# A change to a kernel

A Trainium2 kernel in raw Bass. Each change is traced through the code before it is run; then its result is given, and at the end why.

## The inputs

The reference program's inputs, by name, type and shape:

~~~text
x: float32 [6250, 128]
src: int32 [100000]
dst: int32 [100000]
edge_attr_128: float32 [100000, 128]
edge_type_8: int32 [100000]
L0_gnn_W: float32 [128, 128]
L0_gnn_b: float32 [128]
L0_gnn_We: float32 [128, 128]
L0_gnn_be: float32 [128]
L1_gnn_q_w: float32 [128, 128]
L1_gnn_q_b: float32 [128]
L1_gnn_k_w: float32 [128, 128]
L1_gnn_v_w: float32 [128, 128]
L1_gnn_out_w: float32 [128, 128]
L1_gnn_out_b: float32 [128]
L1_gnn_g1: float32 [128]
L1_gnn_b1: float32 [128]
L1_gnn_lin1_w: float32 [512, 128]
L1_gnn_lin1_b: float32 [512]
L1_gnn_lin2_w: float32 [128, 512]
L1_gnn_lin2_b: float32 [128]
L1_gnn_g2: float32 [128]
L1_gnn_b2: float32 [128]
L2_gnn_W1: float32 [8, 128, 256]
L2_gnn_root1: float32 [128, 256]
L2_gnn_b1: float32 [256]
L2_gnn_W2: float32 [8, 256, 128]
L2_gnn_root2: float32 [256, 128]
L2_gnn_b2: float32 [128]
L3_gnn_Wq: float32 [128, 128]
L3_gnn_bq: float32 [128]
L3_gnn_Wk: float32 [128, 128]
L3_gnn_bk: float32 [128]
L3_gnn_Wv: float32 [128, 128]
L3_gnn_bv: float32 [128]
L3_gnn_Wskip: float32 [128, 128]
L3_gnn_bskip: float32 [128]
L3_gnn_Wgate: float32 [256, 128]
L3_gnn_Wfuse: float32 [128, 128]
~~~

## The kernel

This version passes the check below. Parts that the changes do not touch are left out, as marked.

~~~python
from contextlib import ExitStack
import concourse.bass as bass
from concourse import mybir
P = 128
D = 128
N = 6250
E = 100000
NW = 50
NP = NW * P
REST = N - (N // P) * P
LASTW = N // P
T = 832
# ... lines 13 to 16 left out
HS = 8
S = 16
# ... lines 19 to 32 left out
        self.eng, self.sem, self.n = eng, sem, 0
# ... lines 34 to 50 left out
def windows_of(nc, g, engine, first, count=4, at=TA, top=NW - 1):
# ... lines 52 to 64 left out
class Stage:
# ... lines 66 to 71 left out
    def sb(self, name, shape, dt=F32):
        return self.ctx.enter_context(self.nc.sbuf_tensor(f"{self.name}_{name}", shape, dt))
    def ps(self, name, shape=(P, 512), dt=F32):
        return self.ctx.enter_context(self.nc.psum_tensor(f"{self.name}_{name}", list(shape), dt))
def survey(nc, g, sem, a):
# ... lines 77 to 79 left out
    with Stage(nc, "sv") as st:
# ... lines 81 to 87 left out
        first = st.sb("first", [P, NW + 1])
# ... lines 89 to 99 left out
        pf, ps = st.ps("pf"), st.ps("ps")
# ... lines 101 to 240 left out
def tables(nc, g, sem, a, early, scratch):
# ... lines 242 to 252 left out
    with Stage(nc, "tb") as st:
# ... lines 254 to 263 left out
        ps = st.ps("ps")
# ... lines 265 to 461 left out
def sort_edges(nc, g, sem, src, dst, etype, attr):
    LO, HI = P, NW
    S = 4
    with Stage(nc, "so") as st:
# ... lines 466 to 471 left out
        before = st.sb("before", [EP, EP])
        pay_s, idx_s = st.sb("pay_s", [EP, S, 4], I32), st.sb("idx_s", [EP, S], I32)
        frow = st.sb("frow", [EP, S, D])
        ps, pb = st.ps("ps"), st.ps("pb")
        pld, numbered, counted, mm, placed, staged, passed, out = (
# ... lines 477 to 480 left out
        with nc.Block() as block:
# ... lines 482 to 502 left out
            def _(dve):
                with dve.If(dve.value_load(g.unsorted[0:1, 0:1], min_val=0, max_val=E) > 0):
# ... lines 505 to 511 left out
                    for turn in range(2):
# ... lines 513 to 522 left out
                        first = c.n
# ... lines 524 to 535 left out
                        first = c.n
# ... lines 537 to 545 left out
                        nc.vector.tensor_copy(posi[:, :], pos[:, :]).then_inc(numbered, 1)
# ... lines 547 to 549 left out
                    nc.vector.tensor_copy(posi[:, :].unsqueeze(2), pay[:, :, 3:4]).then_inc(numbered, 1)
# ... lines 551 to 559 left out
            def _(pool):
                with pool.If(pool.value_load(g.unsorted[0:1, 0:1], min_val=0, max_val=E) > 0):
                    nc.gpsimd.iota(pay[:, :, 3:4], [[1, EC], [0, 1]], base=0, channel_multiplier=EC).then_inc(staged, 1)
                    def stage(i, s):
                        nc.gpsimd.tensor_copy(idx_s[:, s:s + 1], posi[:, bass.ds(i * S + s, 1)]).then_inc(staged, 1)
                    for turn in range(2):
                        pool.wait_ge(numbered, turn + 1)
# ... lines 567 to 581 left out
                    pool.wait_ge(numbered, 3)
# ... lines 583 to 593 left out
class Nodes:
    def __init__(self, nc, g, sem, st, name, weights, biases, transposed, scale, queries):
        self.nc, self.g, self.queries, self.scale = nc, g, queries, scale
        self.weights, self.biases, self.transposed = weights, biases, transposed
# ... lines 598 to 603 left out
        (self.ld, self.ready, self.squared, self.rooted, self.scaled, self.normed, self.turned, self.moved, self.projected,
         self.biased, self.queried, self.stored, self.h_kept, self.x_kept, self.dv) = (
            sem(f"{name}_{k}") for k in ("ld", "ready", "squared", "rooted", "scaled", "normed", "turned", "moved",
# ... lines 607 to 614 left out
    def load(self, sp):
        for k in range(3):
            sp.dma_start(self.w[:, k * D:(k + 1) * D], self.weights[k]).then_inc(self.ld, 16)
# ... lines 618 to 660 left out
    def scales(self, dve, k):
        nc = self.nc
        dve.wait_ge(self.rooted, k + 1)
        nc.vector.reciprocal(self.rstd[:, :], self.rstd[:, :]).then_inc(self.scaled, 1)
        dve.wait_ge(self.scaled, 2 * k + 1)
        nc.vector.tensor_tensor(self.shift[:, :], self.less[:, :], self.rstd[:, :], ALU.mult).then_inc(self.scaled, 1)
    def norm(self, act, k, first=False):
        v = self.window(mybir.EngineType.Activation, k)
        act.wait_ge(self.scaled, 2 * k + 2)
# ... lines 670 to 677 left out
    def move(self, act, k):
        act.wait_ge(self.turned, k + 1)
        self.nc.scalar.copy(self.ht[:, :], self.pt[:, 0:D]).then_inc(self.moved, 1)
    def project(self, pe, k, first=False):
# ... lines 682 to 687 left out
    def add_bias(self, dve, k, first=False):
# ... lines 689 to 696 left out
def gather_nodes(nc, g, sem, name, table, index, coef, weights, biases, scale, queries):
    R = 32
    G = 4
    B = 6
    V = 4
    with Stage(nc, name) as st:
        rows = st.sb("rows", [P, R, D])
        sel = st.sb("sel", [P, V, G, P])
        ps = [st.ps(f"ps{b}") for b in range(B)]
        nodes = Nodes(nc, g, sem, st, name, weights, biases, False, scale, queries)
        gathered = [sem(f"{name}_g{r}") for r in range(R // G)]
        sel_made, summed, added = sem(name + "_sel"), sem(name + "_summed"), sem(name + "_added")
        with nc.Block() as block:
            @block.gpsimd
            def _(pool):
                for t in range(MOST):
                    n = t // G
                    if t >= R and t % G == 0:
                        pool.wait_ge(summed, t - R + G)
# ... lines 716 to 730 left out
            def _(act):
                act.wait_ge(nodes.ready, 1)
                for k in range(NW):
                    act.wait_ge(added, min(S * (k + 3) + 12, T))
# ... lines 735 to 738 left out
            def _(pe):
                pe.wait_ge(nodes.ready, 1)
                for t in range(T):
# ... lines 742 to 746 left out
                    if t % 2 == 0 and t >= B:
                        pe.wait_ge(added, t - B + 2)
                    nc.tensor.matmul(ps[t % B][:, 0:D], sel[:, n % V, t % G, :], rows[:, t % R, :],
                                     start=True, stop=True).then_inc(summed, 1)
# ... lines 751 to 758 left out
            def _(dve):
                windows = []
                def make_sel(n):
                    if n >= V:
                        dve.wait_ge(summed, G * (n - V + 1))
                    for s in range(G):
                        t = n * G + s
                        ins = nc.vector.tensor_scalar(sel[:, n % V, s, :], g.iota[:, :], g.dloc[:, t:t + 1],
                                                      coef[:, t:t + 1], ALU.is_equal, ALU.mult)
                    ins.then_inc(sel_made, 1)
                def add(t):
# ... lines 770 to 772 left out
                    if t % 2 == 0:
                        dve.wait_ge(summed, t + 2)
                    if t >= 1:
                        dve.wait_ge(added, t)
                    nc.vector.tensor_tensor(x, x, ps[t % B][:, 0:D], ALU.add).then_inc(added, 1)
# ... lines 778 to 793 left out
def gather_first(nc, g, sem, a, queries, own):
    R = 16
    G = 4
    B = 4
# ... lines 798 to 802 left out
    DVE_, ACT_, SP_ = mybir.EngineType.DVE, mybir.EngineType.Activation, mybir.EngineType.SP
    with Stage(nc, "l0e") as st:
        rows = st.sb("rows", [P, R, 2 * D])
        sel = st.sb("sel", [P, 2, G, P])
        narrow = st.sb("narrow", [P, 2, P, G], BF16)
        numbers, dloc16 = st.sb("numbers", [P, P, G], BF16), st.sb("dloc16", [P, T], BF16)
# ... lines 809 to 811 left out
        deg, both, part, more, has = (st.sb("deg", [P, 1]), st.sb("both", [P, 2]), st.sb("part", [P, 2]), st.sb("more", [P, 1]),
                                      st.sb("has", [P, 1]))
# ... lines 814 to 820 left out
        ps = [st.ps(f"ps{b}") for b in range(B)]
# ... lines 822 to 838 left out
        with nc.Block() as block:
            @block.gpsimd
            def _(pool):
                for t in range(T):
                    if t >= R and t % G == 0:
                        pool.wait_ge(summed, t - R + G)
# ... lines 845 to 847 left out
            def _(sp):
# ... lines 849 to 863 left out
                def steps(features):
                    def rows_of(i):
                        first = windows_of(nc, g, SP_, R * i, R, 0, E - P)
# ... lines 867 to 897 left out
            def _(act):
                def widen(n, b):
                    act.wait_ge(chosen, n + 1)
                    reach(act, summed, G * (n - 1))
                    nc.scalar.copy(sel[:, b, :, :], narrow[:, b, :, :].rearrange("p n t -> p t n")).then_inc(widened, 1)
# ... lines 903 to 915 left out
                def move_sums(k):
                    act.wait_ge(turned0, k + 1)
                    reach(act, multiplied0, k)
                    nc.scalar.copy(zt[:, :, :].rearrange("p k f -> p (k f)"), pzt[:, 0:2 * D]).then_inc(moved0, 1)
# ... lines 920 to 933 left out
                def norm(k):
                    v = window_of(nc, g, ACT_, k)
                    act.wait_ge(scaled, 2 * k + 2)
# ... lines 937 to 940 left out
                def move(k):
# ... lines 942 to 944 left out
                    nc.scalar.copy(ht[:, :], ph[:, 0:D]).then_inc(moved, 1)
# ... lines 946 to 977 left out
            def _(pe):
                def tile(i, r):
# ... lines 980 to 985 left out
                    nc.tensor.matmul(ps[r % B][:, 2 * D:W0], sel[:, r // G % 2, r % G, :], of_rel[:, r // G % 2, r % G, :],
                                     start=True, stop=True).then_inc(summed, 1)
# ... lines 988 to 1035 left out
            def _(dve):
                c = Chain(dve, dv)
                def add(t, s, w):
                    dve.wait_ge(summed, t + 1)
                    reach(dve, added, t)
                    one = acc[:, bass.ds(w * W0, W0)]
                    nc.vector.tensor_tensor(one, one, ps[s][:, 0:W0], ALU.add).then_inc(added, 1)
                def choose(n, b):
# ... lines 1044 to 1048 left out
                    nc.vector.tensor_tensor(
                        of_rel[:, b, :, :], g.rel[:, bass.ds(G * n, G)].unsqueeze(2).broadcast_to([P, G, RELS]),
                        g.iota[:, 0:RELS].unsqueeze(1).broadcast_to([P, G, RELS]), ALU.is_equal).then_inc(chosen, 1)
# ... lines 1052 to 1083 left out
                def scales(k):
                    dve.wait_ge(rooted, k + 1)
                    nc.vector.reciprocal(rstd[:, :], rstd[:, :]).then_inc(scaled, 1)
                    dve.wait_ge(scaled, 2 * k + 1)
                    nc.vector.tensor_tensor(shift[:, :], less[:, :], rstd[:, :], ALU.mult).then_inc(scaled, 1)
# ... lines 1089 to 1123 left out
                nc.vector.tensor_copy(numbers[:, :, :], g.iota[:, :].unsqueeze(2).broadcast_to([P, P, G]))
# ... lines 1125 to 1148 left out
def after_first(nc, g, sem):
    W0 = 2 * D + RELS
    acc3 = g.acc0[:, :].rearrange("p (w f) -> p w f", f=W0)
    with Stage(nc, "l0b") as st:
        pc = st.ps("pc")
# ... lines 1154 to 1172 left out
def attention_edges(nc, g, sem, name, heads, queries, first, acc, aw):
    HD = D // heads
    G = 4
    GS = S // G
    R = 48
    RG = R // G
    V = 4
    own = 2 * heads if first else heads
    with Stage(nc, name) as st:
# ... lines 1182 to 1185 left out
        sel = st.sb("sel", [P, V, G, P])
        ve = st.sb("ve", [P, V, G, aw])
        prod = st.sb("prod", [P, 2, G, D])
        mask = st.sb("mask", [P, 2, 4, P], BF16)
        ends = st.sb("ends", [HS, 2, 2, S])
        scores = st.sb("scores", [P, 2, S * HS])
        both = st.sb("both", [P, 2 * P])
        spread_sb = st.sb("spread", [P, 2, S])
        over = st.sb("over", [HS, T + 1])
        back = st.sb("back", [HS, S])
        mine = st.sb("mine", [P, 2, S])
        carry = st.sb("carry", [P, 2])
        join = st.sb("join", [P, 2, P])
        top = st.sb("top", [P, P])
        low = st.sb("low", [P, P])
        ex = st.sb("ex", [P, P])
        mf = st.sb("mf", [P, P])
        weights = st.sb("weights", [P, 2, 2, S, HS])
        fall = st.sb("fall", [HS, 1])
        alpha = st.sb("alpha", [HS, 1])
        diag = st.sb("diag", [HS, 2 * HS])
        factor = st.sb("factor", [P, 2 * HS])
# ... lines 1208 to 1214 stand in the diff
        (set_up, selt_made, widened, looked, used, reduced, sel_made, scores_turned, scanned, spread, summarised, carried,
         handed, picked, picked_sum, joined, topped, fell, shifted, firsts, expd, alphad, diagd, ex_turned, alpha_spread,
         factored, scaled, weighted, beside, summed, added, taken) = (
            sem(f"{name}_{k}") for k in (
# ... lines 1219 to 1224 stand in the diff
            @block.gpsimd
            def _(pool):
                for t in range(MOST):
                    n = t // G
                    if t >= R and t % G == 0:
                        pool.wait_ge(weighted, n - RG + 1)
                    pool.indirect_dma_start(rows[:, t % R, :], None, g.pair_d,
                                            bass.IndirectOffsetOnAxis(g.src_i[:, t:t + 1], 0)).then_inc(gathered[n % RG], 16)
            @block.sync
            def _(sp):
                for s in range(NS):
# ... lines 1236 to 1240 left out
                    if s >= 2:
                        sp.wait_ge(fell, s - 1)
                        if first:
# ... lines 1244 to 1246 left out
                    sp.dma_start(ends[:, b, :, :], view(g.ends_d.tensor, s * S, [[0, HS], [TA, 2], [1, S]])) \
                        .then_inc(mask_in[b], 16)
            @block.tensor
            def _(pe):
                held = {}
                def look_up(n):
                    if n % GS == 0:
                        held["ws"] = windows_of(nc, g, mybir.EngineType.PE, n * G, S)
                    ws = held["ws"][n % GS * G:n % GS * G + G]
                    pe.wait_ge(widened, n // GS + 1)
                    if n >= 2:
                        pe.wait_ge(used, n - 1)
                    for i in range(G):
                        mm = nc.tensor.matmul(pq[n % 2][:, i * D:(i + 1) * D], wide[:, n // GS % 2, n % GS * G + i, :],
                                              queries[:, bass.ds(ws[i] * D, D)], start=True, stop=True)
                    mm.then_inc(looked, 1)
                def turn_scores(b):
# ... lines 1264 to 1270 stand in the diff
                    pe.wait_ge(spread, b + 1)
                    if b >= 1:
                        pe.wait_ge(carried, 2 * b)
                    nc.tensor.matmul(pb[0:HS, P:P + 2 * S], g.by_head[:, :], spread_sb[:, :, :].rearrange("p k s -> p (k s)"),
                                     start=True, stop=True).then_inc(summarised, 1)
                def hand_back(b):
                    pe.wait_ge(carried, 2 * b + 2)
                    if b >= 1:
                        pe.wait_ge(picked, b)
                    nc.tensor.matmul(pb[:, 160:160 + S], g.of_head[:, :], over[:, b * S:(b + 1) * S], start=True, stop=True)
                    nc.tensor.matmul(pb[:, 160 + S:160 + 2 * S], g.of_head[:, :], back[:, :],
# ... lines 1282 to 1287 stand in the diff
                        mm = nc.tensor.transpose(px[:, 1, :, :].rearrange("p s h -> p (s h)"), mf[:, :], g.ident[:, :])
                    mm.then_inc(ex_turned, 1)
                def spread_alpha(b):
                    pe.wait_ge(diagd, b + 1)
                    if b >= 1:
                        pe.wait_ge(factored, b)
                    nc.tensor.matmul(pb[:, 192:192 + 2 * HS], g.ones[0:HS, :], diag[:, :],
                                     start=True, stop=True).then_inc(alpha_spread, 1)
                def sum_up(t):
                    n = t // G
                    if t % G == 0:
                        pe.wait_ge(weighted, n + 1)
                        pe.wait_ge(beside, n + 1)
                        pe.wait_ge(sel_made, n + 1)
                    if t >= 6 and t % 2 == 0:
                        pe.wait_ge(added, t - 4)
                    nc.tensor.matmul(slot(t), sel[:, n % V, t % G, :], ve[:, n % V, t % G, :],
                                     start=True, stop=True).then_inc(summed, 1)
# ... lines 1306 to 1308 left out
                for s in range(NS + 2):
# ... lines 1310 to 1313 left out
                    if s < NS:
                        look_up(GS * s + 2)
# ... lines 1316 to 1320 left out
                    if s < NS:
                        look_up(GS * s + 3)
# ... lines 1323 to 1325 left out
                    if s < NS - 1:
                        look_up(GS * s + 4)
                        look_up(GS * s + 5)
# ... lines 1329 to 1337 left out
            def _(act):
                def widen(s):
                    act.wait_ge(selt_made, s + 1)
                    if s >= 2:
                        act.wait_ge(looked, GS * (s - 1))
                    nc.scalar.copy(wide[:, s % 2, :, :], selt[:, s % 2, :, :]).then_inc(widened, 1)
                def exps(b):
                    act.wait_ge(fell, b + 1)
                    if b >= 1:
                        act.wait_ge(diagd, b)
                    nc.scalar.activation(alpha[:, :], fall[:, :], ACT.Exp).then_inc(alphad, 1)
                    act.wait_ge(shifted, b + 1)
                    if b >= 1:
                        act.wait_ge(ex_turned, b)
                    nc.scalar.activation(ex[:, :], low[:, :], ACT.Exp).then_inc(expd, 1)
                    act.wait_ge(alphad, b + 1)
                    if b >= 1:
                        act.wait_ge(alpha_spread, b)
                    nc.scalar.activation(diag[:, 0:HS], g.ident[0:HS, 0:HS], ACT.Copy, scale=alpha[:, 0:1]).then_inc(diagd, 1)
                def take_weights(b):
                    act.wait_ge(ex_turned, b + 1)
                    if b >= 2:
                        act.wait_ge(weighted, GS * (b - 1))
                        act.wait_ge(beside, GS * (b - 1))
                    kinds = 2 if first else 1
                    nc.scalar.copy(weights[:, b % 2, 0:kinds, :, :], px[:, 0:kinds, :, :]).then_inc(taken, 1)
                def put_beside(n):
                    b = n // GS
                    act.wait_ge(taken, b + 1)
                    if n >= V:
                        act.wait_ge(summed, G * (n - V + 1))
                    k = n % GS * G
                    if first:
                        ins = nc.scalar.copy(ve[:, n % V, :, D:].rearrange("p i (k h) -> p i k h", k=2),
                                             weights[:, b % 2, :, k:k + G, :].rearrange("p k i h -> p i k h"))
                    else:
                        ins = nc.scalar.copy(ve[:, n % V, :, D:], weights[:, b % 2, 0, k:k + G, 0:heads])
                    ins.then_inc(beside, 1)
                act.wait_ge(set_up, 1)
                widen(0)
                widen(1)
                for b in range(NS):
                    if b + 2 < NS:
                        widen(b + 2)
                    exps(b)
                    take_weights(b)
                    for j in range(GS):
                        put_beside(GS * b + j)
            @block.vector
            def _(dve):
                windows = {}
                def make_selt(s):
                    dve.wait_ge(local_in[s % 2], 16 * (s // 2 + 1))
                    if s >= 2:
                        dve.wait_ge(widened, s - 1)
                    nc.vector.tensor_scalar(selt[:, s % 2, :, :].rearrange("p s e -> p (s e)"), local[:, s % 2, :],
                                            g.tile_f[:, 0:1], None, ALU.is_equal).then_inc(selt_made, 1)
# ... lines 1395 to 1401 stand in the diff
                    r = n % RG * G
                    dve.wait_ge(gathered[n % RG], 16 * (G * (n // RG) + min(G, MOST - n * G)))
                    dve.wait_ge(looked, n + 1)
                    if n >= 2:
                        dve.wait_ge(reduced, n - 1)
                    nc.vector.tensor_tensor(prod[:, n % 2, :, :], pq[n % 2][:, :].rearrange("p (s f) -> p s f", f=D),
                                            rows[:, r:r + G, D:], ALU.mult).then_inc(used, 1)
                def reduce(n):
                    s, j = n // GS, n % GS
# ... lines 1411 to 1413 left out
                    to = scores[:, s % 2, j * G * HS:(j + 1) * G * HS].rearrange("p (s h) -> p s h", h=HS)[:, :, 0:heads]
                    nc.vector.tensor_reduce(to, prod[:, n % 2, :, :].rearrange("p s (h d) -> p s h d", h=heads),
                                            X, ALU.add).then_inc(reduced, 1)
                def scan_forward(b):
# ... lines 1418 to 1421 left out
                    nc.vector.tensor_tensor_scan(both[:, 0:P], mask[:, b % 2, 0, :], pb[:, 0:P], FAR,
                                                 ALU.add, ALU.max).then_inc(scanned, 1)
                def scan_back(b):
                    nc.vector.tensor_tensor_scan(both[:, 2 * P - 1:P - 1:-1], mask[:, b % 2, 1, ::-1], pb[:, P - 1::-1], FAR,
                                                 ALU.add, ALU.max).then_inc(scanned, 1)
                def spread_ends(b):
# ... lines 1428 to 1430 left out
                    nc.vector.tensor_tensor(spread_sb[:, :, :], g.by_tile[:, :].unsqueeze(1).broadcast_to([P, 2, S]),
                                            both[:, P - 1:P + 1].unsqueeze(2).broadcast_to([P, 2, S]),
                                            ALU.mult).then_inc(spread, 1)
                def scan_carries(b):
# ... lines 1435 to 1438 left out
                    nc.vector.tensor_tensor_scan(over[:, b * S + 1:(b + 1) * S + 1], ends[:, b % 2, 0, :], pb[0:HS, P:P + S],
                                                 over[:, b * S:b * S + 1], ALU.add, ALU.max).then_inc(carried, 1)
                    nc.vector.tensor_tensor_scan(back[:, S - 2::-1], ends[:, b % 2, 1, S - 1:0:-1],
                                                 pb[0:HS, P + 2 * S - 1:P + S:-1], FAR, ALU.add, ALU.max).then_inc(carried, 1)
                def pick(b):
# ... lines 1444 to 1446 left out
                    nc.vector.tensor_tensor(mine[:, :, :], pb[:, 160:160 + 2 * S].rearrange("p (k s) -> p k s", k=2),
                                            g.by_tile[:, :].unsqueeze(1).broadcast_to([P, 2, S]), ALU.mult).then_inc(picked, 1)
# ... lines 1449 to 1460 left out
                def take_top(b):
                    dve.wait_ge(joined, 2 * b + 2)
                    if b >= 1:
                        dve.wait_ge(shifted, b)
                        dve.wait_ge(fell, b)
                        if first:
                            dve.wait_ge(firsts, b)
                    nc.vector.tensor_tensor(top[:, :], join[:, 0, :], join[:, 1, :], ALU.max).then_inc(topped, 1)
                def shift(b):
                    dve.wait_ge(topped, b + 1)
                    if b >= 1:
                        dve.wait_ge(alphad, b)
                        dve.wait_ge(expd, b)
                        if first:
                            dve.wait_ge(ex_turned, b)
                    nc.vector.scalar_tensor_tensor(fall[:, :], mask[0:HS, b % 2, 2, 0:1], over[:, b * S:b * S + 1],
                                                   top[0:HS, 0:1], ALU.add, ALU.subtract).then_inc(fell, 1)
                    nc.vector.tensor_tensor(low[:, :], pb[:, 0:P], top[:, :], ALU.subtract).then_inc(shifted, 1)
                    if first:
                        nc.vector.scalar_tensor_tensor(mf[:, :], mask[:, b % 2, 0, :], -1.0, top[:, :],
# ... lines 1481 to 1487 stand in the diff
                                            ALU.mult, ALU.add).then_inc(factored, 1)
                def scale_lead(b):
                    ws = windows_of(nc, g, mybir.EngineType.DVE, b * S)
                    windows.update({b * S + i: ws[i] for i in range(G)})
                    dve.wait_ge(factored, b + 1)
                    if b >= 1:
                        dve.wait_ge(added, S * b)
                    part = acc[:, bass.ds(ws[0] * aw, D)].rearrange("p (h d) -> p h d", h=heads)
                    nc.vector.tensor_tensor(part, part, factor[:, 0:heads].unsqueeze(2).broadcast_to([P, heads, HD]),
                                            ALU.mult).then_inc(scaled, 1)
                    part = acc[:, bass.ds(ws[0] * aw + D, own)]
                    nc.vector.tensor_tensor(part, part, factor[:, 0:own], ALU.mult).then_inc(scaled, 1)
                def weigh(n):
                    k, r = n % GS * G, n % RG * G
                    dve.wait_ge(taken, n // GS + 1)
                    if n >= V:
# ... lines 1504 to 1510 stand in the diff
                        ws = windows_of(nc, g, mybir.EngineType.DVE, t)
                        windows.update({t + i: ws[i] for i in range(G)})
                    w = windows.pop(t)
                    dve.wait_ge(summed, t // 2 * 2 + 2)
                    if t % S == 0:
                        dve.wait_ge(scaled, 2 * (t // S) + 2)
                    if t >= 1:
# ... lines 1518 to 1529 stand in the diff
                    if has_a:
                        product(GS * s)
                    if has_b:
                        scan_forward(b)
                    if has_z:
                        add(S * z + 8)
                    if has_b:
                        scan_back(b)
                    if has_z:
                        add(S * z + 9)
                    if has_a:
                        reduce(GS * s)
                    if has_b:
                        spread_ends(b)
                        make_sel(GS * b)
# ... lines 1545 to 1548 left out
                    if has_a:
                        product(GS * s + 1)
                    if has_z:
                        add(S * z + 11)
                    if has_b:
                        scan_carries(b)
                        make_sel(GS * b + 1)
                    if has_a:
                        reduce(GS * s + 1)
                    if has_z:
                        add(S * z + 12)
                    if has_a:
                        product(GS * s + 2)
# ... lines 1562 to 1565 left out
                    if has_b:
                        pick_sum(b)
                        make_sel(GS * b + 2)
                    if has_a:
                        reduce(GS * s + 2)
# ... lines 1571 to 1574 left out
                    if has_a:
                        product(GS * s + 3)
# ... lines 1577 to 1580 left out
                    if has_b:
                        shift(b)
                        make_sel(GS * b + 3)
                    if has_a:
                        reduce(GS * s + 3)
                    if has_b:
                        make_factor(b)
                        weigh(GS * b)
                        scale_lead(b)
                        weigh(GS * b + 1)
                        add(S * b)
                    if has_b:
                        add(S * b + 1)
                        weigh(GS * b + 2)
                        add(S * b + 2)
                        weigh(GS * b + 3)
                        for k in range(3, 8):
                            add(S * b + k)
def layer1(nc, g, sem, a, queries, own):
# ... lines 1600 to 1602 left out
    G = 4
# ... lines 1604 to 1608 left out
    with Stage(nc, "l1") as st:
        with Stage(nc, "l1acc") as sacc:
# ... lines 1611 to 1615 left out
            with Stage(nc, "l1d") as sd:
# ... lines 1617 to 1629 left out
                ps = [sd.ps(f"ps{b}") for b in range(8)]
                pt, po, pw = ps[0:2], ps[2:4], ps[4:7]
                pz, pf = ps[0:RZ], ps[RZ:8]
# ... lines 1633 to 1635 left out
                (dv, ready, expd, coefs, weighted, summed, wt, wc, turned, moved, mixed, taken, spread, rooted, scaled,
                 x1_ready, hidden, biased, leaked, fused, added, last_scaled, normed, back, left) = (
                    sem("l1d_" + k) for k in (
                        "dv", "ready", "exp", "coefs", "weighted", "summed", "wt", "wc", "turned", "moved", "mixed",
# ... lines 1640 to 1652 left out
                with nc.Block() as block:
# ... lines 1654 to 1671 left out
                    def _(pool):
                        pool.wait_ge(coefs, 1)
                        for k in range(NG):
                            lo, hi = of_group(k)
                            pool.wait_ge(v_in[part_of(k)], 16)
                            nc.gpsimd.tensor_tensor(by_head(v3, lo, hi), by_head(v3, lo, hi), per_head(own3, lo, hi),
                                                    ALU.mult).then_inc(weighted, 1)
                    @block.scalar
                    def _(act):
# ... lines 1681 to 1685 left out
                        nc.scalar.copy(ow[:, :], pw[0][:, 0:D]).then_inc(wc, 1)
                        for k in range(NG):
# ... lines 1688 to 1690 left out
                            nc.scalar.copy(zt[:, k % 2, 0:cols(k)[1]], pt[k % 2][:, 0:cols(k)[1]]).then_inc(moved, 1)
                        act.wait_ge(wt, 2)
                        nc.scalar.copy(w1[:, :, :].rearrange("p k f -> p (k f)"), pw[1][:, :]).then_inc(wc, 1)
                        act.wait_ge(wt, 3)
                        nc.scalar.copy(w2[:, :, :].rearrange("p k f -> p (k f)"), pw[2][:, :]).then_inc(wc, 1)
# ... lines 1696 to 1713 left out
                    def _(pe):
                        pe.wait_ge(ob_in, 32)
                        nc.tensor.transpose(pw[0][:, 0:D], oraw[:, :], g.ident[:, :]).then_inc(wt, 1)
                        def turn(k):
                            lo, hi = of_group(k)
                            pe.wait_ge(summed, k + 1)
# ... lines 1720 to 1724 left out
                        def mix(k):
                            pe.wait_ge(moved, k + 1)
                            if k >= 2:
                                pe.wait_ge(taken, k - 1)
# ... lines 1729 to 1751 left out
                        def narrow(i):
                            if i >= 2:
                                pe.wait_ge(added, i - 1)
# ... lines 1755 to 1761 left out
                        pe.wait_ge(taken, NG)
# ... lines 1763 to 1778 left out
                    def _(dve):
# ... lines 1780 to 1799 left out
                        def add_own(k):
                            lo, hi = of_group(k)
                            dve.wait_ge(dv, at[k])
                            dve.wait_ge(weighted, k + 1)
                            nc.vector.tensor_tensor(acc3[:, lo:hi, 0:D], acc3[:, lo:hi, 0:D], v3[:, lo:hi, :],
                                                    ALU.add).then_inc(summed, 1)
                        def leave(k):
                            dve.wait_ge(mixed, k + 1)
                            dve.wait_ge(h_in[part_of(k)], 16)
                            nc.vector.scalar_tensor_tensor(yt[:, cols(k)[0]], po[k % 2][:, 0:cols(k)[1]], ob[:, 0:1],
                                                           yt[:, cols(k)[0]], ALU.add, ALU.add).then_inc(taken, 1)
                        def count(part, k, lo, hi, sem_, need):
                            dve.wait_ge(sem_, need)
                            ins = nc.vector.bn_stats(part[:, k, :], yt[:, lo:min(hi, N)])
                            ins.then_inc(dv, 1)
# ... lines 1815 to 1840 left out
                        def widen_in(i):
                            if i >= 3:
                                dve.wait_ge(added, i - 2)
# ... lines 1844 to 1851 left out
                        def add_in(i):
                            dve.wait_ge(fused, i + 1)
                            dve.wait_ge(x1_ready, i + 1)
                            nc.vector.scalar_tensor_tensor(yt[:, i * CH:(i + 1) * CH], pf[i % 2][:, 0:CH], vec[:, 2:3],
                                                           x1[:, i % 3, :], ALU.add, ALU.add).then_inc(added, 1)
# ... lines 1857 to 1874 left out
def gather_relations(nc, g, sem, name, table, index, width, acc, a):
    R = 16
    G = 4
    B = 5
    LAG = 3
    K3 = 3 * RELS
    with Stage(nc, name) as st:
        rows = st.sb("rows", [P, R, width])
        sel = st.sb("sel", [P, 2, G, P])
# ... lines 1884 to 1888 left out
        ps = [st.ps(f"ps{b}") for b in range(B)]
# ... lines 1890 to 1897 left out
        dv, split, selt_made, counted, marked, weighed, coef_made, sel_made, summed, added = (
            sem(f"{name}_{k}") for k in ("dv", "split", "selt", "counted", "marked", "weighed", "coef", "sel", "summed",
                                         "added"))
        ld, picked, turned, moved, rooted, mult, taken, biased, rtaken = (
            sem(f"{name}_{k}") for k in ("ld", "picked", "turned", "moved", "rooted", "mult", "taken", "biased", "rtaken"))
        stored = [sem(f"{name}_stored{b}") for b in range(2)]
        with nc.Block() as block:
            @block.gpsimd
            def _(pool):
                for t in range(MOST):
                    if t >= R and t % G == 0:
                        pool.wait_ge(summed, t - R + G)
# ... lines 1910 to 1912 left out
            def _(sp):
                def store(k):
                    v = window_of(nc, g, mybir.EngineType.SP, k)
                    sp.wait_ge(taken, 2 * k + 2)
# ... lines 1917 to 1935 left out
            def _(act):
                for k in range(NW):
                    v = window_of(nc, g, mybir.EngineType.Activation, k)
                    act.wait_ge(added, tiles_before(k))
# ... lines 1940 to 1945 left out
                    nc.scalar.copy(ht[:, k % 2, :], pt[:, 0:HID]).then_inc(moved, 1)
                    if k >= 2:
                        act.wait_ge(stored[k % 2], 16 * (k // 2))
                    for b in range(2):
                        act.wait_ge(mult, 2 * k + b + 1)
                        nc.scalar.copy(msg[:, k % 2, b * 512:(b + 1) * 512], pm[:, :]).then_inc(taken, 1)
            @block.tensor
            def _(pe):
# ... lines 1954 to 1978 left out
                def multiply(k, b):
                    pe.wait_ge(taken, 2 * k + b)
# ... lines 1981 to 1987 left out
                for t in range(T):
# ... lines 1989 to 1991 left out
                    if t >= B:
                        pe.wait_ge(added, t - B + 1)
                    if t < MOST:
                        pe.wait_ge(gathered[t % R], 16 * (t // R + 1))
                    nc.tensor.matmul(ps[t % B][:, 0:width], sel[:, t // G % 2, t % G, :], rows[:, t % R, :],
                                     start=True, stop=True).then_inc(summed, 1)
# ... lines 1998 to 2015 left out
            def _(dve):
# ... lines 2017 to 2023 left out
                def mark(s):
                    if s >= 1:
                        dve.wait_ge(weighed, s)
                    nc.vector.tensor_tensor(of_rel[:, :, :],
                                            g.rel[:, s * S:(s + 1) * S].unsqueeze(2).broadcast_to([P, S, K3]),
                                            g.third[:, :, :].rearrange("p k r -> p (k r)").unsqueeze(1)
                                            .broadcast_to([P, S, K3]), ALU.is_equal).then_inc(marked, 1)
# ... lines 2031 to 2040 left out
                def add(t, w):
                    dve.wait_ge(summed, t + 1)
                    if t >= 1:
                        dve.wait_ge(added, t)
                    part = acc[:, bass.ds(w * width, width)]
                    nc.vector.tensor_tensor(part, part, ps[t % B][:, 0:width], ALU.add).then_inc(added, 1)
# ... lines 2047 to 2066 left out
                for n in range(T // G):
# ... lines 2068 to 2070 left out
                    if n >= 2:
                        dve.wait_ge(summed, (n - 1) * G)
                    if q == 0:
                        dve.wait_ge(coef_made, s + 1)
                    for j in range(G):
                        t = n * G + j
                        ins = nc.vector.tensor_scalar(sel[:, n % 2, j, :], g.iota[:, :], g.dloc[:, t:t + 1],
                                                      g.coef[:, t:t + 1], ALU.is_equal, ALU.mult)
                        if j == G - 1:
                            ins.then_inc(sel_made, 1)
# ... lines 2081 to 2099 left out
def layer2(nc, g, sem, a):
    with Stage(nc, "l2") as st:
        acc = st.sb("acc", [P, NW * HID])
        with Stage(nc, "l2a") as s1:
# ... lines 2104 to 2115 left out
            (ld, dv, meaned, squared, evened, rooted, scaled, normed, turned, moved, mult, tk_a, tk_d, added, taken) = (
                sem("l2a_" + k) for k in ("ld", "dv", "meaned", "squared", "evened", "rooted", "scaled", "normed", "turned",
                                          "moved", "mult", "tka", "tkd", "added", "taken"))
            stored = [sem(f"l2a_stored{b}") for b in range(2)]
            with nc.Block() as block:
# ... lines 2121 to 2132 left out
                def _(act):
# ... lines 2134 to 2143 left out
                    def norm(v):
                        act.wait_ge(scaled, v // W + 1)
                        nc.scalar.activation(g.h[:, v * D:(v + 1) * D], g.x[:, v * D:(v + 1) * D], ACT.Relu,
                                             bias=shift[:, v:v + 1], scale=rstd[:, v:v + 1]).then_inc(normed, 1)
                    def move(v):
# ... lines 2149 to 2151 left out
                        nc.scalar.copy(ht[:, v % 2, :], pt[v % 2][:, 0:D]).then_inc(moved, 1)
# ... lines 2153 to 2160 left out
                    for v in range(NW):
# ... lines 2162 to 2165 left out
                        for b in range(2):
                            act.wait_ge(mult, 4 * v + b + 1)
                            nc.scalar.copy(msg[:, v % 2, b * 512:(b + 1) * 512], pm[:, b, :]).then_inc(tk_a, 1)
# ... lines 2169 to 2175 left out
                def _(pe):
# ... lines 2177 to 2183 left out
                    for v in range(NW):
# ... lines 2185 to 2187 left out
                        if v >= 1:
                            pe.wait_ge(added, v)
                        nc.tensor.matmul(pr[:, 0:HID], ht[:, v % 2, :], root[:, :], start=True, stop=True).then_inc(taken, 1)
# ... lines 2191 to 2196 left out
                def _(dve):
# ... lines 2198 to 2206 left out
                    def scales(k):
# ... lines 2208 to 2210 left out
                        nc.vector.tensor_tensor(shift[:, ks], less[:, ks], rstd[:, ks], ALU.mult).then_inc(scaled, 1)
# ... lines 2212 to 2235 left out
def layer3(nc, g, sem, a, out):
    H = 2
    AW = D + H
    with Stage(nc, "l3") as st:
# ... lines 2240 to 2248 left out
        with Stage(nc, "l3o") as so:
# ... lines 2250 to 2258 left out
            px = [so.ps(f"px{b}") for b in range(3)]
            pg = [so.ps(f"pg{b}") for b in range(3)]
            ld, dv, halved, scaled, turned, moved, mixed, biased, gated, acted, apart, weighed, joined, summed, sent = (
# ... lines 2262 to 2398 left out
def gnn_stack(nc, a, out):
    with ExitStack() as ctx:
        sem = Semaphores(nc)
        def sb(name, shape, dt=F32):
            return ctx.enter_context(nc.sbuf_tensor(name, shape, dt))
        g = Held()
        g.iota_i, g.tile_i = sb("iota_i", [P, P], I32), sb("tile_i", [P, TB], I32)
        g.iota, g.tile_f = sb("iota", [P, P]), sb("tile_f", [P, TB])
# ... lines 2407 to 2439 left out
        first = middle.enter_context(Stage(nc, "l1t"))
# ... lines 2441 to 2474 left out
~~~

## The check

Each version is built for the chip and then run in the instruction-level simulator with its race detector on. The run must end, and the outputs must be finite and agree with the reference within bounds. A version can fail by a data race, a semaphore race, a deadlock, NaN or inf, wrong values, a read of memory that it has not written, or a refusal by the build. The simulator fills memory that was never written with NaN and refuses most reads of bytes that still belong to an earlier tile.

## Change 1, to the kernel above

~~~diff
--- before.py
+++ after.py
@@ -1208,7 +1208,9 @@
         pq = [st.ps(f"pq{b}") for b in range(2)]
         pb = st.ps("pb")
         ps = [st.ps(f"ps{b}") for b in range(3)]
-        px = pb[:, 2 * P:4 * P].rearrange("p (k s h) -> p k s h", k=2, h=HS)
+        pw = st.ps("pw")
+        px = pw[:, 0:2 * P].rearrange("p (k s h) -> p k s h", k=2, h=HS)
+        numbers = st.ps("numbers")
         gathered = [sem(f"{name}_g{r}") for r in range(RG)]
         local_in = [sem(f"{name}_local{b}") for b in range(2)]
         mask_in = [sem(f"{name}_mask{b}") for b in range(2)]
@@ -1219,6 +1221,7 @@
                 "set_up", "selt", "widened", "looked", "used", "reduced", "sel", "scturn", "scanned", "spread", "summar",
                 "carried", "handed", "picked", "picksum", "joined", "topped", "fell", "shifted", "firsts", "expd", "alphad",
                 "diagd", "exturn", "alspread", "factored", "scaled", "weighted", "beside", "summed", "added", "taken"))
+        numbered = sem(f"{name}_numbered")
         def slot(t):
             return ps[t // 2 % 3][:, t % 2 * aw:(t % 2 + 1) * aw]
         with nc.Block() as block:
@@ -1264,7 +1267,6 @@
                     pe.wait_ge(reduced, GS * (b + 1))
                     if b >= 1:
                         pe.wait_ge(shifted, b)
-                        pe.wait_ge(taken, b)
                         pe.wait_ge(factored, b)
                     nc.tensor.transpose(pb[:, 0:P], scores[:, b % 2, :], g.ident[:, :]).then_inc(scores_turned, 1)
                 def summarise(b):
@@ -1282,6 +1284,8 @@
                                      start=True, stop=True).then_inc(handed, 1)
                 def turn_weights(b):
                     pe.wait_ge(expd, b + 1)
+                    if b >= 1:
+                        pe.wait_ge(weighted, GS * b)
                     mm = nc.tensor.transpose(px[:, 0, :, :].rearrange("p s h -> p (s h)"), ex[:, :], g.ident[:, :])
                     if first:
                         pe.wait_ge(firsts, b + 1)
@@ -1395,7 +1399,7 @@
                 def make_sel(n):
                     if n >= V:
                         dve.wait_ge(summed, G * (n - V + 1))
-                    nc.vector.tensor_tensor(sel[:, n % V, :, :], g.iota[:, :].unsqueeze(1).broadcast_to([P, G, P]),
+                    nc.vector.tensor_tensor(sel[:, n % V, :, :], numbers[:, 0:P].unsqueeze(1).broadcast_to([P, G, P]),
                                             g.dloc[:, n * G:(n + 1) * G].unsqueeze(2).broadcast_to([P, G, P]),
                                             ALU.is_equal).then_inc(sel_made, 1)
                 def product(n):
@@ -1481,7 +1485,6 @@
                                                        ALU.is_lt, ALU.mult).then_inc(firsts, 1)
                 def make_factor(b):
                     dve.wait_ge(alpha_spread, b + 1)
-                    dve.wait_ge(taken, b + 1)
                     if b >= 1:
                         dve.wait_ge(scaled, 2 * b)
                     nc.vector.tensor_scalar(factor[:, :], pb[:, 192:192 + 2 * HS], g.lead[:, b:b + 1], g.rest[:, b:b + 1],
@@ -1504,7 +1507,7 @@
                         dve.wait_ge(summed, G * (n - V + 1))
                     nc.vector.tensor_tensor(ve[:, n % V, :, 0:D].rearrange("p s (h d) -> p s h d", h=heads),
                                             rows[:, r:r + G, 0:D].rearrange("p s (h d) -> p s h d", h=heads),
-                                            weights[:, n // GS % 2, 0, k:k + G, 0:heads].unsqueeze(3).broadcast_to([P, G, heads, HD]),
+                                            px[:, 0, k:k + G, 0:heads].unsqueeze(3).broadcast_to([P, G, heads, HD]),
                                             ALU.mult).then_inc(weighted, 1)
                 def add(t):
                     if t not in windows:
@@ -1518,12 +1521,14 @@
                         dve.wait_ge(added, t)
                     part = acc[:, bass.ds(w * aw, aw)]
                     nc.vector.tensor_tensor(part, part, slot(t), ALU.add).then_inc(added, 1)
+                nc.vector.tensor_copy(numbers[:, 0:P], g.iota[:, :]).then_inc(numbered, 1)
                 nc.vector.memset(over[:, 0:1], FAR)
                 nc.vector.memset(back[:, :], FAR)
                 nc.vector.memset(scores[:, :, :], 0.0)
                 nc.vector.memset(diag[:, :], 0.0)
                 nc.vector.memset(acc[:, :], 0.0).then_inc(set_up, 1)
                 make_selt(0)
+                dve.wait_ge(numbered, 1)
                 for s in range(NS + 2):
                     b, z = s - 1, s - 2
                     has_a, has_b, has_z = s < NS, 0 <= b < NS, z >= 0
~~~

### Trace

**Step 1. The hunks.**
- Allocation: two new PSUM tensors in `attention_edges`, `pw` and `numbers`, each `(P, 512)` fp32. `px` moves from `pb[:, 256:512]` to `pw[:, 0:256]`.
- A new semaphore `numbered`.
- `turn_scores`: `pe.wait_ge(taken, b)` is dropped before the write of `pb[:, 0:P]`.
- `turn_weights`: `pe.wait_ge(weighted, GS * b)` is added for b >= 1 before the write of `px`.
- `make_sel`: in0 becomes `numbers[:, 0:P]` in place of `g.iota`.
- `make_factor`: `dve.wait_ge(taken, b + 1)` is dropped before the read of `pb[:, 192:208]`.
- `weigh`: in1 becomes `px[:, 0, k:k + G, 0:heads]` in place of the SBUF copy `weights`.
- Prologue: `tensor_copy(numbers[:, 0:P], g.iota)` increments `numbered`; `dve.wait_ge(numbered, 1)` stands before the loop.

**Step 2. PSUM space and shapes.** Banks in this stage: `pq` 2, `pb` 1, `ps` 3, `pw` 1, `numbers` 1, which is 8 of 8. Does an outer stage hold a bank? For layer 1, `l1d` allocates `ps` with `range(8)` inside `l1` and `l1acc`, so those two hold none. For layer 3, lines 2240 to 2248 are left out, so nothing is shown to hold one there. `px` needs k * s * h = 2 * 16 * 8 = 256 columns, and `pw[:, 0:2 * P]` gives 256, i.e. 1 KiB inside one bank. No SBUF is added.

**Step 3. The new semaphore.** `numbered` takes the stage's name as prefix and has one increment and one wait, both on the vector queue. The stage has 12 + 2 + 2 + 32 semaphores before it. The allocator at lines 34 to 50 is left out; one more name is small beside what the kernel already makes per stage.

**Step 4. `numbers`: who writes before the first read?** The only writer is the `tensor_copy` in the prologue, 128 fp32 columns into PSUM by VectorE, a 4-byte write and so legal. The source `g.iota` is the operand `make_sel` used before. A same-engine read after a write on VectorE needs a wait or an explicit drain; the Trainium skill's VectorE page says that the automatic DRAIN does not make it safe. The first reader is `make_sel(0)` at s = 1, and `dve.wait_ge(numbered, 1)` stands before the loop. `make_selt(0)` runs before that wait but reads `local` and `g.tile_f` only. No other engine names that bank, so it cannot collide. In `make_sel` the inputs are one PSUM tensor and `g.dloc` in SBUF, within the limit of one PSUM tensor input. The broadcast `[P, 1, P]` to `[P, G, P]` matches the output. The values are the same 0..127.

**Step 5. `pw` bank: PE write, then ACT read, then DVE read.** For batch b:
- PE: the transposes into `px[:, 0]` and, if `first`, `px[:, 1]`; the last increments `ex_turned` to b + 1. MATMULs complete in order, so that one increment covers both.
- ACT: `take_weights` waits `ex_turned >= b + 1`, reads `px`, increments `taken`.
- DVE: `weigh(n)` waits `taken >= n // GS + 1`. For n = 4b..4b+3 that is b + 1, so its read starts after the ACT read has completed and, through it, after the PE write.

The bank is thus never read by ACT and DVE at once within a batch. Across batches: `turn_weights(1)` waits `weighted >= 4`, which is `weigh(0..3)`, all of batch 0. `turn_weights(b)` waits 4b, which is weigh up to n = 4b - 1. The last of those followed `taken >= b`, so the ACT read of batch b - 1 is covered as well. ACT's `take_weights(b)` then needs `ex_turned >= b + 1`, which lies behind the same 4b. With b = 0 there is nothing earlier to protect. For the last, b = NS - 1, the rule is the same.

**Step 6. Can the new PE wait deadlock?** `turn_weights(b)` already waits `expd >= b + 1`. That Exp waits `shifted >= b + 1`, and `shift(b)` is issued by DVE in trip s = b + 1. `weigh(4b - 1)` is issued near the end of trip s = b. Example, b = 1: `shift(1)` is in trip s = 2, `weigh(3)` in trip s = 1. Middle, b = 20: `shift(20)` in trip 21, `weigh(79)` in trip 20. The vector queue is FIFO, so once `expd` reaches b + 1 the value `weighted >= 4b` is already reached or imminent without any further PE work. The wait adds no edge that the previous wait did not imply in issue order, so no cycle arises although PE lines 1310 to 1337 are partly left out.

**Step 7. `turn_scores` without `taken`.** What did that wait protect? ACT read `px` out of the `pb` bank. After the move, the printed ACT body reads `selt`, `fall`, `low`, `g.ident`, `px` and `weights`; none is in `pb`. DVE readers of `pb` from batch b - 1: `shift` (waited by `shifted, b`) and `make_factor` (waited by `factored, b`). The scans and `pick` precede these in the same FIFO queue with PE waits of their own, unchanged. Did a later PE write of `px` lean on it? Not on it alone: ACT issues the Exp of batch b after `take_weights(b - 1)`, so `expd >= b + 1` covers that read, and Step 5's `weighted` wait covers it too.

**Step 8. `make_factor` without `taken`.** It reads `pb[:, 192:208]` after `alpha_spread >= b + 1`. Could PE be writing the `pb` bank meanwhile? If `turn_weights(b)` follows `spread_alpha(b)`, it now writes `pw`, another bank. The next `pb` write is `turn_scores(b + 1)`, which waits `factored >= b + 1`. And the `spread_alpha(b)` write against DVE's read of `pb[:, 0:P]` in `shift(b)`: `diagd` comes from an activation issued after ACT's wait on `shifted >= b + 1`, so that stays ordered. The dropped wait leaves nothing uncovered, since `weigh` carries its own `taken` wait.

**Step 9. Operands and values in `weigh`.** in0 `rows` is SBUF, in1 `px` PSUM: legal. `px[:, 0, k:k + G, 0:heads]` is `[P, 4, heads]`, unsqueezed and broadcast to `[P, 4, heads, HD]`, as before; k = n % 4 * 4 runs 0, 4, 8, 12 inside s = 16. The copy `weights` was fp32 of the same bytes, so values do not change. The index has no b % 2, which is right only because `px` holds a single batch, guaranteed by Step 5.

**Step 10. `weights` itself.** It still feeds `put_beside`, and `take_weights(b)` waits `beside >= GS * (b - 1)`, so slot b % 2 is free. The remaining `weighted` wait there is merely redundant.

**Step 11. Weighing.** No fault came out. The riskiest new access is DVE's read of `px` in `weigh`, against the next batch's transposes and ACT's copy; it is closed by `pe.wait_ge(weighted, GS * b)` together with `dve.wait_ge(taken, n // GS + 1)`. The remaining doubt is a PSUM bank held outside in layer 3's unprinted lines. The forecast is a pass.

Verdict before the run: it passes the check (chance of passing: 90 in 100).

### Result

The version passed the check. It also gave the right result on a Trainium2 chip.

## Why change 1 passed

A near version failed with a data race:

~~~text
PsumBankConflict: PSUM bank conflict (core 0): PE WRITE(l1te_pw) and the earlier DVE READ(l1te_pw) both use PSUM bank 6, partitions 0-31, and nothing orders them: the earlier instruction is DVE instruction #2353 and engine PE is only synchronized with DVE instructions through #2351.
Prior Instruction I-25963 : DVE TensorTensor out=[dt.float32@l1te_sel_set+1536:[[2048, 128], [1, 512]]] in=[dt.float32@l1te_pw_set+256:[[512, 128], [0, 4], [1, 128]], dt.float32@dloc_set+12:[[896, 128], [1, 4], [0, 128]]] op=AluOpType.is_equal  update:S[l1te_sel]++1
[cut]
~~~

From that version to this one (the hunks that bear on the fault; 8 others are left out):

~~~diff
--- before.py
+++ after.py
@@ -1210,5 +1211,5 @@
         pw = st.ps("pw")
         px = pw[:, 0:2 * P].rearrange("p (k s h) -> p k s h", k=2, h=HS)
-        numbers = pw[:, 2 * P:3 * P]
+        numbers = st.ps("numbers")
         gathered = [sem(f"{name}_g{r}") for r in range(RG)]
         local_in = [sem(f"{name}_local{b}") for b in range(2)]
@@ -1391,5 +1400,5 @@
                     if n >= V:
                         dve.wait_ge(summed, G * (n - V + 1))
-                    nc.vector.tensor_tensor(sel[:, n % V, :, :], numbers.unsqueeze(1).broadcast_to([P, G, P]),
+                    nc.vector.tensor_tensor(sel[:, n % V, :, :], numbers[:, 0:P].unsqueeze(1).broadcast_to([P, G, P]),
                                             g.dloc[:, n * G:(n + 1) * G].unsqueeze(2).broadcast_to([P, G, P]),
                                             ALU.is_equal).then_inc(sel_made, 1)
@@ -1513,5 +1522,5 @@
                     part = acc[:, bass.ds(w * aw, aw)]
                     nc.vector.tensor_tensor(part, part, slot(t), ALU.add).then_inc(added, 1)
-                nc.vector.tensor_copy(numbers, g.iota[:, :])
+                nc.vector.tensor_copy(numbers[:, 0:P], g.iota[:, :]).then_inc(numbered, 1)
                 nc.vector.memset(over[:, 0:1], FAR)
                 nc.vector.memset(back[:, :], FAR)
~~~

It could most easily have broken where `make_sel` reads `numbers` while PE writes `px`. `numbers = st.ps("numbers")` keeps the two in different banks.

In the near version the table was `pw[:, 2 * P:3 * P]`, in the bank of `px`. Its message names DVE #2353 reading `pw` at +256 and `dloc` at +12. With G = 4 that is `make_sel(3)`, issued just after `shift(0)`. PE was synchronized only through #2351. The message does not name the PE instruction. It is likely the first transpose of `turn_weights(0)`: `expd` follows `shifted`, so it covers `shift(0)` only through the write of `low`, and not the `make_sel(3)` behind it. The columns were disjoint, yet the bank was shared.

The rule is that two engines may not be in one PSUM bank and quadrant unordered. The message shows the checker applying it, and the Trainium skill's PSUM page says that such a collision is a hardware error.

Inside `pw`, the remaining accesses form a chain: `ex_turned` orders ACT's copy behind PE, `taken` orders `weigh` behind that copy, and `pe.wait_ge(weighted, GS * b)` orders the next transposes behind all of batch b - 1. The `numbers` bank has only DVE as its user, and `dve.wait_ge(numbered, 1)` orders its first read behind its write.

The trace in hindsight. The forecast was right. Step 4 decided the place where the near version broke ("No other engine names that bank"); step 5 decided the `pw` chain. One list is false: step 7 says the printed ACT body "reads `selt`, `fall`, `low`, `g.ident`, `px` and `weights`"; it also reads `alpha`, as `scale=alpha[:, 0:1]`. That is SBUF, so the closing stands. Recounted and right: 8 banks, 12 + 2 + 2 + 32 semaphores, `weighted` 4b, trips 1/2 and 20/21. Steps 2, 3, 6 and 8 lean partly on left-out lines (outer banks, the allocator, the PE order); the pass settles these for the build and the simulator, and the chip gave the right result too.

To carry over. When a constant or operand moves into PSUM, check every other engine's accesses to that whole bank, not just the overlapping columns, and find the semaphore or the separate bank that keeps each pair apart.
